# A change to a kernel

A Trainium2 kernel in raw Bass. Each change is traced through the code before it is run; then its result is given, and at the end why.

## The inputs

The reference program's inputs, by name, type and shape:

~~~text
x: float32 [4, 256, 256]
ctx_512: float32 [4, 256, 64]
L0_attn_Wv: float32 [256, 256]
L0_attn_Wg: float32 [256, 256]
L0_attn_bg: float32 [256]
L0_attn_Wq: float32 [256, 256]
L0_attn_bq: float32 [256]
L0_attn_Wo: float32 [256, 256]
L0_xattn_W_k: float32 [64, 64]
L0_xattn_b_k: float32 [64]
L0_xattn_ln_gamma: float32 [256]
L0_xattn_ln_beta: float32 [256]
L0_ffn_router_w: float32 [256, 8]
L0_ffn_gate_w: float32 [8, 256, 256]
L0_ffn_up_w: float32 [8, 256, 256]
L0_ffn_down_w: float32 [8, 256, 256]
L0_ffn_shared_gate_w: float32 [256, 256]
L0_ffn_shared_up_w: float32 [256, 256]
L0_ffn_shared_down_w: float32 [256, 256]
~~~

## The kernel

This version passes the check below. Parts that the changes do not touch are left out, as marked.

~~~python
from contextlib import ExitStack
import concourse.bass as bass
from concourse import mybir
from concourse.alu_op_type import AluOpType as ALU
ACT = mybir.ActivationFunctionType
AX = mybir.AxisListType
F32 = mybir.dt.float32
F32R = mybir.dt.float32r
BF16 = mybir.dt.bfloat16
U32 = mybir.dt.uint32
I32 = mybir.dt.int32
P = 128
LN_EPS = 1e-5
SIM_EPS = 1e-6
DECAY = 0.95
PE_ORDER = """
# ... lines 17 to 40 stand in the diff
    turned1_lo:1 memory:0 centre_kv:0 centre_kv:1 residual2:0 turned1_lo:2 memory:1 sim_stats:0
    turned1_lo:3 residual2:1 sim_scale:0 memory:2 residual3:0 sim_stats:1 residual2:2 sim_scale:1
    memory:3 turned3_lo:0 sim_stats:2 residual3:1 residual2:3 route:0 sim_scale:2 shared_hidden:0
    turned3_lo:1 sim_stats:3 residual3:2 route:1 sim_scale:3 destination:0 destination:1 residual3:3
    turned3_lo:2 shared_hidden:1 route:2 shared_add:0 turned3_lo:3 destination:2 route:3
    destination:3 shared_hidden:2 shared_add:1 slot_table:3 shared_hidden:3 shared_add:2
# ... lines 47 to 59 stand in the diff
        name, _, n = item.partition(":")
        yield name, int(n)
def decoder_kernel(nc, x, ctx_in, Wv, Wg, bg, Wq, bq, Wo, W_k, b_k, gamma, beta,
                   router_w, gate_w, up_w, down_w, sh_gate_w, sh_up_w, sh_down_w, out):
    B, S, D = x.shape
    C = ctx_in.shape[2]
    E = router_w.shape[1]
    KT = D // P
    TB = S // P
    NT = B * TB
    N = B * S
    NS = (N + E * (P - 1)) // P
# ... lines 72 to 80 left out
    TILE_RING = 2 * KT
# ... lines 82 to 86 left out
    with ExitStack() as ctx:
        def sb(name, shape, dt=F32):
            return ctx.enter_context(nc.sbuf_tensor(name, shape, dt))
        def bank(name):
            return ctx.enter_context(nc.psum_tensor(name, [P, 512], F32))
        def sem(name):
            return ctx.enter_context(nc.semaphore(name))
# ... lines 94 to 100 stand in the diff
        xT3_hi = sb("xT3_hi", [P, 2, KT, S], F32R)
        xT3_lo = sb("xT3_lo", [P, 2, KT, S], F32R)
# ... lines 103 to 110 stand in the diff
        dn_hi = sb("dn_hi", [P, E, KT, D], F32R)
        dn_lo = sb("dn_lo", [P, E, KT, D], F32R)
        kvT_all = sb("kvT_all", [C, B, S])
        kv_rows = sb("kv_rows", [P, B, KT, C])
# ... lines 115 to 121 left out
        ez = sb("ez", [P, TB, S])
        hs = xn1
# ... lines 124 to 132 left out
        ident = sb("ident", [P, P])
        below = sb("below", [P, P], BF16)
        ones = sb("ones", [P, P], BF16)
        expo = sb("expo", [P, TB])
# ... lines 137 to 143 stand in the diff
        io_s = sb("io_s", [1, NS])
        bn = sb("bn", [P, 4, B, TB, 6])
        mv = sb("mv", [P, 4, B, TB, 2])
        vareps = sb("vareps", [P, 4, B, TB])
        rstd = sb("rstd", [P, 4, B, TB])
        shift = sb("shift", [P, 4, B, TB])
        eps_row = sb("eps_row", [P, B, TB])
        nmax = sb("nmax", [P, B, TB])
        ssum = sb("ssum", [P, B, TB])
        rsum = sb("rsum", [P, B, TB])
# ... lines 154 to 159 stand in the diff
        dest_f = sb("dest_f", [P, NT])
        dest = sb("dest", [P, NT], U32)
# ... lines 162 to 171 left out
        xg = xs
        xgT_hi, xgT_lo = xT1_hi[:, :, :, 0:P], xT1_lo[:, :, :, 0:P]
        hT_hi, hT_lo = xT1_hi[:, :, :, P:2 * P], xT1_lo[:, :, :, P:2 * P]
        rh = tg
        ry = tq[:, :, :, :].rearrange("p b k s -> p (b k) s")
        bT, bU, bG, bQ, bV, bO, bS, bM = [bank(n) for n in ("bT", "bU", "bG", "bQ", "bV", "bO", "bS", "bM")]
# ... lines 178 to 188 stand in the diff
            spare += n
            return bT[0:1, spare - n:spare]
        ntile, tile_s, te_f, offset = ps_row(E), ps_row(NS), ps_row(NS), ps_row(NS)
        psX, psH, psGU, psY = [psT, psS], [psU, psM], [bG, bQ], [psV, psO]
        x_in = [sem(f"x_in{b}") for b in range(B)]
        small_in = {n: sem(f"{n}_in") for n in ("wk", "ctx", "bk", "bias", "wo", "gamma", "beta", "rw", "shd")}
        stage_in = [sem(f"stage_in{r}") for r in range(RING)]
        unit_hi, proj_lo, unit_lo = sem("unit_hi"), sem("proj_lo"), sem("unit_lo")
        ident_raw, ident_made, below_raw, consts_made = sem("ident_raw"), sem("ident_made"), sem("below_raw"), sem("consts_made")
        dve_consts, rows_raw, rows_ready, pad_made = sem("dve_consts"), sem("rows_raw"), sem("rows_ready"), sem("pad_made")
        half_bias, rw_split = sem("half_bias"), sem("rw_split")
        KINDS = LN1, LN2, SIM, LN3 = range(4)
        bn_raw, stats, eps_added, rstd_made, negated, shift_made = ([sem(f"{n}{kind}") for kind in KINDS] for n in
                                                           ("bn_raw", "stats", "eps_added", "rstd_made", "negated", "shift_made"))
# ... lines 203 to 213 stand in the diff
                                               for n in ("ctx_t", "ctxT_made", "kv_done", "kvT_made"))
        kv_rows_done, kv_rows_made = sem("kv_rows_done"), sem("kv_rows_made")
        kv_mean_made, kv_centred, eps_row_made = sem("kv_mean_made"), [sem(f"kv_centred{h}") for h in range(2)], sem("eps_row_made")
# ... lines 217 to 223 stand in the diff
        down_done, y_made = sem("down_done"), sem("y_made")
        added = [sem(f"added{r}") for r in range(TILE_RING)]
# ... lines 226 to 232 stand in the diff
                      (rows(down_w[e]), dn_hi[:, e], dn_lo[:, e])]
        SHARED_LO = 2
# ... lines 235 to 240 left out
        def pad_regions(queue, engine, first, last):
# ... lines 242 to 244 left out
            for e in range(first, last):
                queue.dma_start(x_sorted[bass.ds(count[e - first] + e * REGION, P), :], pad[:, :]).then_inc(padded, 16)
        block = ctx.enter_context(nc.Block())
        @block.sync
        def _(sp):
            def load_x(b):
                sp.dma_start(res[:, b * TB:(b + 1) * TB, :], x[b].rearrange("(t p) d -> p t d", p=P)).then_inc(x_in[b], 16)
# ... lines 252 to 260 left out
            def load(name, dst, src, scattered_words=False):
                sp.dma_start(dst, src, allow_slow_non_contiguous=scattered_words).then_inc(small_in[name], 16)
# ... lines 263 to 278 left out
            sp.wait_ge(pad_made, 1)
            sp.dma_start(x_sorted[E * REGION:E * REGION + P, :], pad[:, :]).then_inc(padded, 16)
            for n in range(PROJ, len(units)):
                load_unit(n)
# ... lines 283 to 289 stand in the diff
            pad_regions(sp, mybir.EngineType.SP, 0, E // 2)
            def first_rows(s, n):
                _, values = nc.values_load_multi_w_load_instructions(
                    tr[0:1, bass.ds(s, n)], engines=[mybir.EngineType.SP], min_val=0, max_val=E * REGION,
                    skip_runtime_bounds_check_because="slot_table's rows start a tile of a region or the padding behind them")
                return values
            def load_rows(r, row):
                sp.dma_start(xg[:, r, :], x_sorted[bass.ds(row, P), :]).then_inc(xg_in[r], 16)
            sp.wait_ge(table_made, 1)
# ... lines 299 to 304 stand in the diff
                store_base(b)
            with sp.Fori(0, NS // TILE_RING - 1) as i:
                row = first_rows(i * TILE_RING + TILE_RING, TILE_RING)
                for q in range(TILE_RING):
                    sp.wait_ge(tx_done, i * TILE_RING + (q + 1))
                    sp.wait_ge(tid_made, i * TILE_RING + (q + 1))
                    load_rows(q, row[q])
            row = first_rows(NS - NS % TILE_RING, NS % TILE_RING)
            for q in range(NS % TILE_RING):
                sp.wait_ge(tx_done, NS - NS % TILE_RING - TILE_RING + q + 1)
                sp.wait_ge(tid_made, NS - NS % TILE_RING - TILE_RING + q + 1)
                load_rows(q, row[q])
        @block.gpsimd
        def _(pool):
            g = nc.gpsimd
            g.memset(ident[:, :], 0.0).then_inc(ident_raw, 1)
            g.memset(expo[:, :], -0.5).then_inc(ident_raw, 1)
# ... lines 322 to 335 left out
            def sim_eps(b):
                pool.wait_ge(stats[LN2], b + 1)
                g.tensor_scalar(eps_row[:, b, :], mv[:, LN2, b, :, 1], SIM_EPS / SIM_SCALE ** 2, LN_EPS * SIM_EPS / SIM_SCALE ** 2,
                                ALU.mult, ALU.add).then_inc(eps_row_made, 1)
            def rsqrt(kind, b):
                pool.wait_ge(stats[kind], b + 1)
                if kind == SIM:
                    pool.wait_ge(eps_row_made, b + 1)
                    g.tensor_tensor(vareps[:, kind, b, :], mv[:, kind, b, :, 1], eps_row[:, b, :], ALU.add).then_inc(eps_added[kind], 1)
                else:
                    g.tensor_scalar(vareps[:, kind, b, :], mv[:, kind, b, :, 1], LN_EPS, None, ALU.add).then_inc(eps_added[kind], 1)
                if kind != SIM and (kind, b) != (LN1, 0):
                    g.tensor_scalar(shift[:, kind, b, :], mv[:, kind, b, :, 0], -1.0, None, ALU.mult).then_inc(negated[kind], 1)
                pool.wait_ge(eps_added[kind], b + 1)
                g.tensor_tensor(rstd[:, kind, b, :], vareps[:, kind, b, :], expo[:, :], ALU.pow).then_inc(rstd_made[kind], 1)
                if kind != SIM and (kind, b) != (LN1, 0):
                    pool.wait_ge(negated[kind], b + 1 if kind != LN1 else b)
# ... lines 353 to 372 stand in the diff
            def weight_lo(n):
                pool.wait_ge(unit_hi, n + 1)
                g.tensor_tensor(units[n][2], stage[:, n % RING], f32(units[n][1]), ALU.subtract).then_inc(unit_lo, 1)
# ... lines 376 to 383 stand in the diff
                pool.wait_ge(tid_made, s + 1)
                pool.wait_ge(y_made, s + 1)
                g.indirect_dma_start(out_rows, bass.IndirectOffsetOnAxis(tid[:, s:s + 1], 0), ry[:, s % TILE_RING, :], None,
                                     bounds_check=N - 1, oob_is_err=False, compute_op=ALU.add).then_inc(added[s % TILE_RING], 16)
            pool.wait_ge(base_out, 16 * B)
            for s in range(NS):
                add_rows(s)
            for r in range(TILE_RING):
                pool.wait_ge(added[r], 16 * ((NS - r + TILE_RING - 1) // TILE_RING))
        @block.scalar
        def _(act):
            a = nc.scalar
            def normalise(kind, b, dst, made):
                act.wait_ge(shift_made[kind], b + 1 if kind != LN1 else b)
                for i in range(TB):
                    last = a.activation(dst[:, i, :], res[:, b * TB + i, :], ACT.Identity, bias=shift[:, kind, b, i:i + 1],
                                        scale=rstd[:, kind, b, i:i + 1])
                last.then_inc(sm[made], 1)
            def norm1(b):
                if b == 1:
                    act.wait_ge(sm["xn1_made"], 1)
# ... lines 405 to 415 stand in the diff
            def turned_wk(_):
                act.wait_ge(wk_t, 1)
                a.copy(wkT[:, :], bM[0:C, 0:C]).then_inc(wkT_made, 1)
            def turned_ctx(h):
                act.wait_ge(ctx_t[h], 1)
                if h == 0:
                    act.wait_ge(rows_ready, 1)
                a.copy(xs[0:C, 2 * h:2 * h + 2, 0:S], (psO, psS)[h][0:C]).then_inc(ctxT_made[h], 1)
            def kv_bias(h):
                act.wait_ge(kv_done[h], 1)
                act.wait_ge(small_in["bk"], 16)
                for i in range(2):
                    last = a.activation(kvT(2 * h + i), (psU, psM)[h][0:C, i, :], ACT.Identity, bias=bk[:, :],
                                        accum_out=kv_sum[:, 2 * h + i:2 * h + i + 1])
                last.then_inc(kvT_made[h], 1)
            def turned_kv(_):
                act.wait_ge(kv_rows_done, 1)
                a.copy(kv_rows[:, :, :, :], ps_kv).then_inc(kv_rows_made, 1)
            def mixed(b):
# ... lines 435 to 438 left out
            def turned1_hi(b):
# ... lines 440 to 449 left out
            def gate_tanh(b):
# ... lines 451 to 456 left out
            def query_tanh(b):
# ... lines 458 to 462 left out
                last.then_inc(sm["tq_made"], 1)
            def turned2(b):
# ... lines 465 to 467 left out
                a.copy(xT2[:, b % 2], psU).then_inc(sm["xT2_made"], 1)
            def softmax_exp(b):
                act.wait_ge(sm["z_made"], b + 1)
                if b >= 1:
                    act.wait_ge(sm["x3_made"], b * TB)
                for i in range(TB):
                    last = a.activation(ez[:, i, :], z[:, i, :], ACT.Exp, bias=nmax[:, b, i:i + 1],
                                        scale=-1.0, accum_out=ssum[:, b, i:i + 1])
                last.then_inc(sm["exp_made"], 1)
# ... lines 477 to 504 stand in the diff
                    halve_biases()
                    halved = True
                if (name, n) == ("shared_tanh", B - 1):
# ... lines 508 to 511 left out
            def rows_hi(s, r, reused):
# ... lines 513 to 515 left out
                a.copy(xgT_hi[:, r], psX[r][:, :, 0:P]).then_inc(xg_hi_made, 1)
            def tile_tanh(s, r, reused):
# ... lines 518 to 524 stand in the diff
                    act.wait_ge(down_done, s - 1)
                a.copy(hT_hi[:, r], psH[r][:, :, 0:P]).then_inc(hT_hi_made, 1)
            def result(s, r, q, n):
# ... lines 528 to 534 stand in the diff
            rows_hi(2, 0, True)
            for s in range(NS + 1):
                if s + 1 < NS:
# ... lines 538 to 547 left out
        def _(dve):
# ... lines 549 to 555 left out
            def statistics(kind, b, tile, updated=None):
                for i in range(TB):
                    if updated:
                        dve.wait_ge(sm[updated], b * TB + i + 1)
                    v.bn_stats(bn[:, kind, b, i, :], tile(i)).then_inc(bn_raw[kind], 1)
                for i in range(TB):
                    dve.wait_ge(bn_raw[kind], b * TB + i + 1)
                    last = v.bn_aggr(mv[:, kind, b, i, :], bn[:, kind, b, i, :])
                last.then_inc(stats[kind], 1)
# ... lines 565 to 567 left out
            def norm1(b):
# ... lines 569 to 573 left out
            def weight_lo(n):
# ... lines 575 to 578 left out
                v.tensor_tensor(xT1_lo[:, b % 2], psT, f32(xT1_hi[:, b % 2]), ALU.subtract).then_inc(sm["xT1_lo_made"], 1)
            def turned3_lo(b):
                dve.wait_ge(sm["xT3_hi_made"], b + 1)
                v.tensor_tensor(xT3_lo[:, b % 2], psM, f32(xT3_hi[:, b % 2]), ALU.subtract).then_inc(sm["xT3_lo_made"], 1)
# ... lines 583 to 600 left out
                    v.scalar_tensor_tensor(res[:, t, :], psO[:, i, :], MEM_SCALE, res[:, t, :], ALU.mult, ALU.add).then_inc(sm["x2_made"], 1)
# ... lines 602 to 612 left out
            def sim_scale(b):
# ... lines 614 to 616 left out
                dve.wait_ge(rstd_made[SIM], b + 1)
# ... lines 618 to 622 left out
                if b >= 1:
                    dve.wait_ge(sm["exp_made"], b)
                for i in range(TB):
                    last = v.tensor_tensor_reduce(z[:, i, :], psS[:, i, :], bet[:, :], -1.0, LARGE, ALU.add, ALU.min,
                                                  nmax[:, b, i:i + 1])
                last.then_inc(sm["z_made"], 1)
            def residual3(b):
# ... lines 630 to 640 stand in the diff
                v.tensor_reduce(mx[:, b, :], ps_lg, AX.X, ALU.max).then_inc(sm["mx_made"], 1)
                dve.wait_ge(sm["mx_made"], n)
# ... lines 643 to 645 left out
                last.then_inc(sm["cand_made"], 1)
                dve.wait_ge(sm["cand_made"], n)
                v.tensor_reduce(idx[:, :], ps_lg, AX.X, ALU.min).then_inc(sm["idx_made"], 1)
                dve.wait_ge(sm["idx_made"], n)
                v.tensor_tensor(onehot[:, b * TB:(b + 1) * TB, :], ps_lg, idx[:, :].unsqueeze(2).to_broadcast([P, TB, E]),
                                ALU.is_equal).then_inc(sm["onehot_made"], 1)
            def destination(b):
                n = b + 1
                tiles = slice(b * TB, (b + 1) * TB)
# ... lines 655 to 657 left out
                v.tensor_tensor(ps_rank, ps_rank, io_reg[:, :, :], ALU.add).then_inc(sm["row_made"], 1)
                dve.wait_ge(sm["row_made"], n)
                v.tensor_tensor(row_e[:, :, :], ps_rank, onehot[:, tiles, :], ALU.mult).then_inc(sm["row_picked"], 1)
# ... lines 661 to 663 left out
                v.tensor_copy(dest[:, tiles], dest_f[:, tiles]).then_inc(sm["dest_made"], 1)
            def slot_table(_):
                step = [0]
                dve.wait_ge(sm["rank_done"], B)
# ... lines 668 to 678 left out
                link(v.tensor_tensor(cmp_s[:, :, :], cmp_s[:, :, :], ntile.unsqueeze(1).to_broadcast([1, NS, E]), ALU.mult))
                link(v.tensor_reduce(preceding[:, :], cmp_s[:, :, :], AX.X, ALU.add))
                link(v.tensor_tensor(offset, tile_s, preceding[:, :], ALU.subtract))
                link(v.tensor_scalar(tr_f[:, :], offset, float(P), None, ALU.mult))
# ... lines 683 to 698 stand in the diff
                dve.wait_ge(rw_split, 1)
                v.tensor_tensor(rw_lo[:, :, :], rw[:, :, :], f32(rw_hi[:, :, :]), ALU.subtract).then_inc(rw_split, 1)
            steps = {"stats1": stats1, "norm1": norm1, "weight_lo": weight_lo, "turned1_lo": turned1_lo,
# ... lines 702 to 705 left out
            for name, n in steps_of(DVE_ORDER):
                steps[name](n)
                if (name, n) == ("memory", 0):
                    split_router()
            def hidden(s, r):
# ... lines 711 to 720 stand in the diff
                v.tensor_tensor(hT_lo[:, r], psH[r][:, :, 0:P], f32(hT_hi[:, r]), ALU.subtract).then_inc(hT_lo_made, 1)
            rows_lo(0, 0, 0)
# ... lines 723 to 744 left out
        def _(pe):
            T = nc.tensor
            def product(out_ap, pairs):
                terms = [(a, c) for a, _, c, _ in pairs] + [(b, c) for _, b, c, _ in pairs] + [(a, d) for a, _, _, d in pairs]
                for i, (l, r) in enumerate(terms):
                    last = T.matmul(out_ap, l, r, start=(i == 0), stop=(i == len(terms) - 1))
                return last
            def turn(ps, rows_of, done):
                for i in range(TB):
                    for k in range(KT):
                        last = T.transpose(ps[:, k, i * P:(i + 1) * P], rows_of[:, i, k * P:(k + 1) * P], ident[:, :])
                last.then_inc(sm[done], 1)
            def turn1(b):
# ... lines 758 to 760 left out
                if b >= 1:
                    pe.wait_ge(sm["xT1_lo_made"], b)
                turn(psT, xn1[:, b % 2], "t1_done")
            def turn2(b):
                pe.wait_ge(sm["x2_made"], (b + 1) * TB)
                if b == 0:
                    pe.wait_ge(kvT_made[0], 1)
                else:
# ... lines 769 to 780 stand in the diff
                pe.wait_ge(sm["xT1_lo_made"], b + 1)
                if b >= 1:
                    pe.wait_ge(sm[read], b)
# ... lines 784 to 786 left out
                last.then_inc(sm[done], 1)
            def turn_wk(_):
                pe.wait_ge(small_in["wk"], 16)
                pe.wait_ge(ident_made, 1)
                T.transpose(bM[0:C, 0:C], wk_nat[:, :], ident[0:C, 0:C]).then_inc(wk_t, 1)
# ... lines 792 to 811 left out
            def recall(b):
# ... lines 813 to 823 left out
            def context_mix(b):
# ... lines 825 to 829 left out
            def similarity(b):
# ... lines 831 to 833 left out
                else:
                    pe.wait_ge(sm["z_made"], b)
                for i in range(TB):
                    last = T.matmul(psS[:, i, :], mixT[:, b % 2, i * P:(i + 1) * P], kvT(b), start=True, stop=True)
                last.then_inc(sm["sim_done"], 1)
            def router(b):
# ... lines 840 to 851 stand in the diff
                pe.wait_ge(dve_consts, 2)
                pe.wait_ge(sm["onehot_made"], b + 1)
                if b == 0:
                    pe.wait_ge(sm["xT1_lo_made"], B)
# ... lines 856 to 861 left out
                for i in range(1, TB):
                    for t in range(first, first + i):
                        last = T.matmul(ps_rank[:, i, :], ones[:, :], onehot[:, t, :], start=False, stop=True)
                if b == B - 1:
# ... lines 866 to 888 stand in the diff
                                        start=(k == 0), stop=(k == KT - 1))
                last.then_inc(sm["sd_done"], 1)
            steps = {"turn1": turn1, "turn2": turn2, "turn3": turn3, "turn_wk": turn_wk, "turn_ctx": turn_ctx,
                     "kv": kv, "turn_kv": turn_kv, "context_mix": context_mix, "recall": recall, "similarity": similarity,
# ... lines 893 to 901 stand in the diff
            def rows_turn(s, r, q, loads, reused):
                pe.wait_ge(xg_in[q], loads * 16)
# ... lines 904 to 913 left out
            def gate_up(s, r, e, reused):
                pe.wait_ge(xg_lo_made, s + 1)
                if reused:
                    pe.wait_ge(rh_made, s - 1)
                product(psGU[r][:, :], [(xgT_hi[:, r, k, :], xgT_lo[:, r, k, :], gu_hi[:, e, k, :], gu_lo[:, e, k, :])
                                        for k in range(KT)]).then_inc(gu_done, 1)
            def hidden_turn(s, r, reused):
                pe.wait_ge(rh_made, s + 1)
# ... lines 922 to 926 left out
            def down(s, r, e, reused):
                pe.wait_ge(hT_lo_made, s + 1)
                if reused:
                    pe.wait_ge(y_made, s - 1)
                product(psY[r][:, 0, :], [(hT_hi[:, r, k, :], hT_lo[:, r, k, :], dn_hi[:, e, k, :], dn_lo[:, e, k, :])
                                          for k in range(KT)]).then_inc(down_done, 1)
            pe.wait_ge(table_made, 1)
            e = experts(0, NS)
# ... lines 935 to 945 stand in the diff
                if s < NS:
                    hidden_turn(s, s % 2, s >= 2)
                if s >= 1 and s != NS - 1:
# ... lines 949 to 973 left out
~~~

## The check

Each version is built for the chip and then run in the instruction-level simulator with its race detector on. The run must end, and the outputs must be finite and agree with the reference within bounds. A version can fail by a data race, a semaphore race, a deadlock, NaN or inf, wrong values, a read of memory that it has not written, or a refusal by the build. The simulator fills memory that was never written with NaN and refuses most reads of bytes that still belong to an earlier tile.

## Change 1, to the kernel above

~~~diff
--- before.py
+++ after.py
@@ -17,24 +17,24 @@
     turn1:0 turn_wk:0 turn_ctx:0 turn_ctx:1 gate:0 query:0 value:0 turn1:1 kv:0 kv:1 query:1 gate:1
     recall:0 turn1:2 turn_kv:0 turn2:0 value:1 context_mix:0 gate:2 similarity:0 turn1:3 recall:1
     query:2 turn2:1 value:2 context_mix:1 gate:3 similarity:1 recall:2 query:3 turn2:2 value:3
-    context_mix:2 turn3:0 similarity:2 recall:3 router:0 shared_up:0 turn2:3 router_turn:0
-    shared_gate:0 context_mix:3 turn3:1 similarity:3 router:1 rank:0 shared_gate:1 router_turn:1
-    shared_down:0 rank:1 shared_up:1 turn3:2 router:2 router_turn:2 shared_gate:2 turn3:3 rank:2
-    shared_up:2 router:3 router_turn:3 rank:3 shared_down:1 shared_gate:3 shared_up:3 shared_down:2
-    shared_down:3
+    context_mix:2 turn3:0 similarity:2 recall:3 router:0 turn2:3 shared_gu:0 context_mix:3 turn3:1
+    similarity:3 router:1 rank:0 shared_turn:0 shared_down:0 rank:1 shared_gu:1 turn3:2 router:2
+    turn3:3 rank:2 shared_gu:2 router:3 rank:3 shared_turn:1 shared_down:1 shared_gu:3 shared_turn:2
+    shared_down:2 shared_turn:3 shared_down:3
 """.split()
 ACT_ORDER = """
     weight_hi:0 weight_hi:1 turned1_hi:0 weight_hi:2 turned_ctx:0 gate_tanh:0 turned_ctx:1 norm1:1
     query_tanh:0 turned_wk:0 turned1_hi:1 weight_hi:3 norm1:2 weight_hi:4 kv_bias:0 kv_bias:1
     weight_hi:5 weight_hi:6 weight_hi:7 gate_tanh:1 turned1_hi:2 turned2:0 turned_kv:0 query_tanh:1
-    weight_hi:8 mixed:0 weight_hi:9 norm1:3 weight_hi:10 gate_tanh:2 turned1_hi:3 weight_hi:11
-    weight_hi:12 weight_hi:13 turned2:1 weight_hi:14 query_tanh:2 softmax_exp:0 mixed:1 weight_hi:15
-    weight_hi:16 weight_hi:17 weight_hi:18 gate_tanh:3 query_tanh:3 turned2:2 norm3:0 weight_hi:19
-    mixed:2 turned3_hi:0 softmax_exp:1 weight_hi:20 router_copy:0 weight_hi:21 turned2:3
-    score_tanh:0 norm3:1 shared_tanh:0 mixed:3 weight_hi:22 turned3_hi:1 softmax_exp:2 router_copy:1
-    score_tanh:1 norm3:2 softmax_exp:3 turned3_hi:2 shared_tanh:1 weight_hi:23 router_copy:2
-    weight_hi:24 norm3:3 turned3_hi:3 weight_hi:25 weight_hi:26 router_copy:3 score_tanh:2
-    weight_hi:27 weight_hi:28 shared_tanh:2 score_tanh:3 shared_tanh:3
+    weight_hi:8 mixed:0 centred:0 weight_hi:9 norm1:3 weight_hi:10 gate_tanh:2 turned1_hi:3
+    weight_hi:11 weight_hi:12 weight_hi:13 turned2:1 weight_hi:14 query_tanh:2 softmax_exp:0 mixed:1
+    centred:1 weight_hi:15 weight_hi:16 weight_hi:17 weight_hi:18 gate_tanh:3 query_tanh:3 turned2:2
+    squares:0 weight_hi:19 mixed:2 centred:2 turned3_hi:0 softmax_exp:1 weight_hi:20 weight_hi:21
+    turned2:3 score_tanh:0 squares:1 shared_tanh:0 shared_turned:0 mixed:3 centred:3 weight_hi:22
+    turned3_hi:1 softmax_exp:2 score_tanh:1 squares:2 softmax_exp:3 turned3_hi:2 shared_tanh:1
+    shared_turned:1 weight_hi:23 weight_hi:24 squares:3 turned3_hi:3 weight_hi:25 weight_hi:26
+    score_tanh:2 weight_hi:27 weight_hi:28 shared_tanh:2 shared_turned:2 score_tanh:3 shared_tanh:3
+    shared_turned:3
 """.split()
 DVE_ORDER = """
     stats1:0 norm1:0 weight_lo:0 weight_lo:1 turned1_lo:0 weight_lo:2 stats1:1 stats1:2 stats1:3
@@ -47,13 +47,13 @@
     shared_add:3
 """.split()
 POOL_ORDER = """
-    rstd1:0 rstd1:1 rstd1:2 rstd1:3 weight_lo:3 weight_lo:4 weight_lo:5 weight_lo:6 sim_eps:0
-    weight_lo:7 weight_lo:8 weight_lo:9 weight_lo:10 sim_rstd:0 weight_lo:11 weight_lo:12 sim_eps:1
-    weight_lo:13 weight_lo:14 weight_lo:15 weight_lo:16 sim_rstd:1 rstd3:0 weight_lo:17 weight_lo:18
-    weight_lo:19 sim_eps:2 sim_rstd:2 rstd3:1 weight_lo:20 scale_rows:0 weight_lo:21 weight_lo:22
-    sim_eps:3 sim_rstd:3 rstd3:2 scale_rows:1 scatter:0 rstd3:3 weight_lo:23 weight_lo:24 scatter:1
-    scale_rows:2 scatter:2 scale_rows:3 scatter:3 weight_lo:25 weight_lo:26 weight_lo:27
-    weight_lo:28
+    rstd1:0 rstd1:1 rstd1:2 rstd1:3 weight_lo:3 weight_lo:4 weight_lo:5 weight_lo:6 centre:0
+    sim_eps:0 weight_lo:7 weight_lo:8 weight_lo:9 weight_lo:10 sim_rstd:0 weight_lo:11 weight_lo:12
+    centre:1 sim_eps:1 weight_lo:13 weight_lo:14 weight_lo:15 weight_lo:16 sim_rstd:1 rstd3:0
+    weight_lo:17 weight_lo:18 weight_lo:19 centre:2 sim_eps:2 sim_rstd:2 rstd3:1 weight_lo:20
+    row_meta:0 weight_lo:21 weight_lo:22 centre:3 sim_eps:3 sim_rstd:3 rstd3:2 row_meta:1 scatter:0
+    rstd3:3 weight_lo:23 weight_lo:24 scatter:1 row_meta:2 scatter:2 row_meta:3 scatter:3
+    weight_lo:25 weight_lo:26 weight_lo:27 weight_lo:28
 """.split()
 def steps_of(order):
     for item in order:
@@ -94,7 +94,7 @@
         res = sb("res", [P, NT, D])
         xs = sb("xs", [P, NT, W])
         xn1 = sb("xn1", [P, 2, TB, D])
-        xn3 = sb("xn3", [P, 2, TB, D])
+        hrow = sb("hrow", [P, 2, TB, D])
         xT1_hi = sb("xT1_hi", [P, 2, KT, S], F32R)
         xT1_lo = sb("xT1_lo", [P, 2, KT, S], F32R)
         xT2 = sb("xT2", [P, 2, KT, S])
@@ -103,8 +103,8 @@
         gqv_hi = sb("gqv_hi", [P, PROJ, KT, D], F32R)
         gqv_lo = sb("gqv_lo", [P, PROJ, KT, D], F32R)
         wo = sb("wo", [P, KT, D])
-        shw_hi = sb("shw_hi", [P, 2, KT, D], F32R)
-        shw_lo = sb("shw_lo", [P, 2, KT, D], F32R)
+        shw_hi = sb("shw_hi", [P, KT, 2 * D], F32R)
+        shw_lo = sb("shw_lo", [P, KT, 2 * D], F32R)
         shd = sb("shd", [P, KT, D])
         gu_hi = sb("gu_hi", [P, E, KT, 2 * D], F32R)
         gu_lo = sb("gu_lo", [P, E, KT, 2 * D], F32R)
@@ -137,7 +137,6 @@
         rw = sb("rw", [P, KT, E])
         rw_hi = sb("rw_hi", [P, KT, E], F32R)
         rw_lo = sb("rw_lo", [P, KT, E], F32R)
-        lgT = sb("lgT", [E, S])
         io_e8 = sb("io_e8", [P, TB, E])
         io_reg = sb("io_reg", [P, TB, E])
         io_k = sb("io_k", [P, E, NT])
@@ -154,6 +153,10 @@
         mx = sb("mx", [P, B, TB])
         sct = sb("sct", [P, B, TB])
         score = sb("score", [P, B, TB])
+        ssq = sb("ssq", [P, B, TB])
+        half_r2 = sb("half_r2", [P, B, TB])
+        minus_m = sb("minus_m", [P, B, TB])
+        meta = sb("meta", [P, NS, 3])
         idx = sb("idx", [P, TB])
         onehot = sb("onehot", [P, NT, E], BF16)
         row_e = sb("row_e", [P, TB, E])
@@ -178,11 +181,11 @@
         def halves(b):
             return b[:, :].rearrange("p (k n) -> p k n", k=2)
         psT, psU, psG, psQ, psV, psO, psS, psM = [halves(b) for b in (bT, bU, bG, bQ, bV, bO, bS, bM)]
-        ps_lgT = bM[0:E, 0:S]
-        ps_lg = bM[:, S:S + TB * E].rearrange("p (t e) -> p t e", e=E)
+        ps_lg = bT[:, P:P + TB * E].rearrange("p (t e) -> p t e", e=E)
         ps_rank = bT[:, 0:TB * E].rearrange("p (t e) -> p t e", e=E)
         ps_count = bT[:, TB * E:TB * E + E]
         ps_kv = bS[:, :].rearrange("p (b k c) -> p b k c", b=B, c=C)
+        unused = bT[:, S:2 * S]
         spare = 2 * TB * E
         def ps_row(n):
             nonlocal spare
@@ -203,11 +206,11 @@
         names = ("xn1_made", "t1_done", "xT1_hi_made", "xT1_lo_made", "g_done", "q_done", "v_done",
                  "tg_made", "tq_made", "stored", "scanned", "loaded", "o_done",
                  "x2_made", "t2_done", "xT2_made", "mix_done", "mixT_made", "sim_done", "scaled",
-                 "z_made", "exp_made", "rsum_made", "x3_made", "xn3_made",
-                 "t3_done", "xT3_hi_made", "xT3_lo_made", "lgT_done", "lgT_copied", "lg_done", "lg_copied",
-                 "mx_made", "sct_made", "score_made", "xs_made", "cand_made", "idx_made", "onehot_made",
+                 "z_made", "exp_made", "rsum_made", "centred", "x3_made", "squared",
+                 "t3_done", "xT3_hi_made", "xT3_lo_made", "lg_done",
+                 "minus_made", "mean_made", "mx_made", "sct_made", "score_made", "scale_made", "meta_made", "half_r2_made", "cand_made", "idx_made", "onehot_made",
                  "rank_done", "row_made", "row_picked", "dest_summed", "dest_made",
-                 "shg_done", "shu_done", "th_made", "ht_made", "h_made", "sd_done", "base_made")
+                 "shared_done", "th_made", "ht_made", "h_made", "hs_done", "hs_made", "sd_done", "base_made")
         sm = {n: sem(n) for n in names}
         wk_t, wkT_made = sem("wk_t"), sem("wkT_made")
         ctx_t, ctxT_made, kv_done, kvT_made = ([sem(f"{n}{h}") for h in range(2)]
@@ -217,7 +220,7 @@
         table_step, counts_made, table_made = sem("table_step"), sem("counts_made"), sem("table_made")
         base_out, padded, scattered = sem("base_out"), sem("padded"), sem("scattered")
         xg_in = [sem(f"xg_in{r}") for r in range(TILE_RING)]
-        tid_made = sem("tid_made")
+        tid_made, meta_copied = sem("tid_made"), sem("meta_copied")
         tx_done, xg_hi_made, xg_lo_made = sem("tx_done"), sem("xg_hi_made"), sem("xg_lo_made")
         gu_done, rth_made, rt_made, rh_made = sem("gu_done"), sem("rth_made"), sem("rt_made"), sem("rh_made")
         th_done, hT_hi_made, hT_lo_made = sem("th_done"), sem("hT_hi_made"), sem("hT_lo_made")
@@ -226,7 +229,7 @@
         def rows(w):
             return w.rearrange("(k p) n -> p k n", p=P)
         units = [(rows(w), gqv_hi[:, i], gqv_lo[:, i]) for i, w in enumerate((Wg, Wq, Wv))]
-        units += [(rows(w), shw_hi[:, i], shw_lo[:, i]) for i, w in enumerate((sh_gate_w, sh_up_w))]
+        units += [(rows(w), shw_hi[:, :, i * D:(i + 1) * D], shw_lo[:, :, i * D:(i + 1) * D]) for i, w in enumerate((sh_gate_w, sh_up_w))]
         for e in range(E):
             units += [(rows(gate_w[e]), gu_hi[:, e, :, 0:D], gu_lo[:, e, :, 0:D]),
                       (rows(up_w[e]), gu_hi[:, e, :, D:2 * D], gu_lo[:, e, :, D:2 * D]),
@@ -283,7 +286,7 @@
                 if n == RING:
                     load("shd", shd[:, :, :], rows(sh_down_w))
             def store_base(b):
-                sp.wait_ge(sm["base_made"], b + 1)
+                sp.wait_ge(sm["base_made"], (b + 1) * TB)
                 sp.dma_start(out_rows[b * S:(b + 1) * S, :].rearrange("(t p) d -> p t d", p=P),
                              res[:, b * TB:(b + 1) * TB, :]).then_inc(base_out, 16)
             sp.wait_ge(counts_made, 1)
@@ -299,6 +302,7 @@
             row = first_rows(0, TILE_RING)
             sp.wait_ge(padded, 16 * (E + 1))
             sp.wait_ge(scattered, 16 * NT)
+            sp.wait_ge(sm["base_made"], TILE_RING)
             for q in range(TILE_RING):
                 load_rows(q, row[q])
             for b in range(B):
@@ -353,20 +357,35 @@
                     pool.wait_ge(rstd_made[kind], b + 1)
                     g.tensor_tensor(shift[:, kind, b, :], shift[:, kind, b, :], rstd[:, kind, b, :],
                                     ALU.mult).then_inc(shift_made[kind], 1)
-            def scale_rows(b):
+            def centre(b):
+                pool.wait_ge(stats[LN2], b + 1)
+                if b == 0:
+                    pool.wait_ge(rows_ready, 1)
+                g.tensor_scalar(minus_m[:, b, :], mv[:, LN2, b, :, 0], -1.0, -1.0 / S, ALU.mult, ALU.add).then_inc(sm["minus_made"], 1)
+                for i in range(TB):
+                    last = g.tensor_scalar(xs[:, b * TB + i, D + 3:D + 4], mv[:, LN2, b, i, 0:1], 1.0 / S, None, ALU.add)
+                last.then_inc(sm["mean_made"], 1)
+            def rstd3(b):
+                pool.wait_ge(sm["squared"], (b + 1) * TB)
+                g.tensor_scalar(vareps[:, LN3, b, :], ssq[:, b, :], 4.0 / D, 4.0 * LN_EPS, ALU.mult, ALU.add).then_inc(eps_added[LN3], 1)
+                pool.wait_ge(eps_added[LN3], b + 1)
+                g.tensor_tensor(rstd[:, LN3, b, :], vareps[:, LN3, b, :], expo[:, :], ALU.pow).then_inc(rstd_made[LN3], 1)
+                pool.wait_ge(rstd_made[LN3], b + 1)
+                g.tensor_tensor(half_r2[:, b, :], rstd[:, LN3, b, :], rstd[:, LN3, b, :], ALU.mult).then_inc(sm["half_r2_made"], 1)
+            def row_meta(b):
+                tiles = slice(b * TB, (b + 1) * TB)
                 pool.wait_ge(sm["sct_made"], b + 1)
+                pool.wait_ge(rstd_made[LN3], b + 1)
                 g.tensor_scalar(score[:, b, :], sct[:, b, :], 0.5, 0.5, ALU.mult, ALU.add).then_inc(sm["score_made"], 1)
                 pool.wait_ge(sm["score_made"], b + 1)
-                if b == 0:
-                    pool.wait_ge(kv_done[0], 1)
-                    pool.wait_ge(kv_done[1], 1)
-                for i in range(TB):
-                    last = g.tensor_scalar(xs[:, b * TB + i, 0:D], xn3[:, b % 2, i, :], score[:, b, i:i + 1], 1.0, ALU.mult, ALU.mult)
-                last.then_inc(sm["xs_made"], 1)
+                pool.wait_ge(rows_ready, 1)
+                g.tensor_tensor(xs[:, tiles, D + 1], score[:, b, :], rstd[:, LN3, b, :], ALU.mult).then_inc(sm["scale_made"], 1)
+                pool.wait_ge(sm["scale_made"], b + 1)
+                g.tensor_tensor(xs[:, tiles, D + 2], xs[:, tiles, D + 1], xs[:, tiles, D + 1], ALU.mult).then_inc(sm["meta_made"], 1)
             def scatter(b):
                 pool.wait_ge(sm["dest_made"], b + 1)
-                pool.wait_ge(sm["xs_made"], b + 1)
-                pool.wait_ge(rows_ready, 1)
+                pool.wait_ge(sm["meta_made"], b + 1)
+                pool.wait_ge(sm["mean_made"], b + 1)
                 for t in range(b * TB, (b + 1) * TB):
                     g.indirect_dma_start(x_sorted, bass.IndirectOffsetOnAxis(dest[:, t:t + 1], 0), xs[:, t, :], None,
                                          bounds_check=E * REGION - 1, oob_is_err=False).then_inc(scattered, 16)
@@ -376,8 +395,8 @@
             steps = {"rstd1": lambda b: rsqrt(LN1, b),
                      "sim_eps": sim_eps,
                      "sim_rstd": lambda b: rsqrt(SIM, b),
-                     "rstd3": lambda b: rsqrt(LN3, b),
-                     "scale_rows": scale_rows, "scatter": scatter, "weight_lo": weight_lo}
+                     "centre": centre, "rstd3": rstd3,
+                     "row_meta": row_meta, "scatter": scatter, "weight_lo": weight_lo}
             for name, n in steps_of(POOL_ORDER):
                 steps[name](n)
             def add_rows(s):
@@ -405,11 +424,23 @@
                 if b >= 2:
                     act.wait_ge(sm["t1_done"], b - 1)
                 normalise(LN1, b, xn1[:, b % 2], "xn1_made")
-            def norm3(b):
-                if b >= 2:
-                    act.wait_ge(sm["t3_done"], b - 1)
-                    act.wait_ge(sm["xs_made"], b - 1)
-                normalise(LN3, b, xn3[:, b % 2], "xn3_made")
+            def centred(b):
+                act.wait_ge(sm["minus_made"], b + 1)
+                act.wait_ge(sm["x2_made"], (b + 1) * TB)
+                if b == 0:
+                    act.wait_ge(kv_done[0], 1)
+                    act.wait_ge(kv_done[1], 1)
+                for i in range(TB):
+                    last = a.activation(xs[:, b * TB + i, 0:D], res[:, b * TB + i, :], ACT.Identity, bias=minus_m[:, b, i:i + 1])
+                last.then_inc(sm["centred"], 1)
+            def squares(b):
+                act.wait_ge(sm["x3_made"], (b + 1) * TB)
+                if b == 0:
+                    act.wait_ge(sm["xT1_lo_made"], B)
+                for i in range(TB):
+                    if b * TB + i >= 1:
+                        act.wait_ge(sm["squared"], b * TB + i)
+                    a.activation(unused, xs[:, b * TB + i, 0:D], ACT.Square, accum_out=ssq[:, b, i:i + 1]).then_inc(sm["squared"], 1)
             def weight_hi(n):
                 act.wait_ge(stage_in[n % RING], 16 * (n // RING + 1))
                 a.copy(units[n][1], stage[:, n % RING]).then_inc(unit_hi, 1)
@@ -477,28 +508,33 @@
             def turned3_hi(b):
                 act.wait_ge(sm["t3_done"], b + 1)
                 if b >= 2:
-                    act.wait_ge(sm["lgT_done"], b - 1)
-                    act.wait_ge(sm["shg_done"], b - 1)
-                    act.wait_ge(sm["shu_done"], b - 1)
+                    act.wait_ge(sm["lg_done"], b - 1)
+                    act.wait_ge(sm["shared_done"], (b - 1) * TB)
                 a.copy(xT3_hi[:, b % 2], psM).then_inc(sm["xT3_hi_made"], 1)
-            def router_copy(b):
-                act.wait_ge(sm["lgT_done"], b + 1)
-                if b >= 1:
-                    act.wait_ge(sm["lg_done"], b)
-                a.copy(lgT[:, :], ps_lgT).then_inc(sm["lgT_copied"], 1)
             def score_tanh(b):
                 act.wait_ge(sm["mx_made"], b + 1)
-                a.activation(sct[:, b, :], mx[:, b, :], ACT.Tanh, scale=0.5).then_inc(sm["sct_made"], 1)
+                act.wait_ge(rstd_made[LN3], b + 1)
+                for i in range(TB):
+                    last = a.activation(sct[:, b, i:i + 1], mx[:, b, i:i + 1], ACT.Tanh, scale=rstd[:, LN3, b, i:i + 1])
+                last.then_inc(sm["sct_made"], 1)
             def shared_tanh(b):
-                act.wait_ge(sm["shg_done"], b + 1)
+                act.wait_ge(rstd_made[LN3], b + 1)
+                if b >= 2:
+                    act.wait_ge(sm["hs_done"], b - 1)
+                for i in range(TB):
+                    act.wait_ge(sm["shared_done"], b * TB + i + 1)
+                    a.activation(hrow[:, b % 2, i, :], psGU[i][:, 0:D], ACT.Tanh,
+                                 scale=rstd[:, LN3, b, i:i + 1]).then_inc(sm["th_made"], 1)
+            def shared_turned(b):
+                act.wait_ge(sm["hs_done"], b + 1)
                 if b >= 2:
                     act.wait_ge(sm["sd_done"], b - 1)
-                a.activation(hs[:, b % 2], psG, ACT.Tanh, scale=0.5).then_inc(sm["th_made"], 1)
-            steps = {"norm1": norm1, "norm3": norm3, "weight_hi": weight_hi, "turned_wk": turned_wk, "turned_ctx": turned_ctx, "kv_bias": kv_bias,
+                a.copy(hs[:, b % 2], psO).then_inc(sm["hs_made"], 1)
+            steps = {"norm1": norm1, "centred": centred, "squares": squares, "weight_hi": weight_hi, "turned_wk": turned_wk, "turned_ctx": turned_ctx, "kv_bias": kv_bias,
                      "turned_kv": turned_kv, "mixed": mixed, "turned1_hi": turned1_hi, "gate_tanh": gate_tanh,
                      "query_tanh": query_tanh, "turned2": turned2, "softmax_exp": softmax_exp,
-                     "turned3_hi": turned3_hi, "router_copy": router_copy, "score_tanh": score_tanh,
-                     "shared_tanh": shared_tanh}
+                     "turned3_hi": turned3_hi, "score_tanh": score_tanh,
+                     "shared_tanh": shared_tanh, "shared_turned": shared_turned}
             halved = False
             for name, n in steps_of(ACT_ORDER):
                 if name in ("gate_tanh", "query_tanh") and not halved:
@@ -518,7 +554,8 @@
                 act.wait_ge(gu_done, s + 1)
                 if reused:
                     act.wait_ge(th_done, s - 1)
-                a.activation(rh[:, r, :], psGU[r][:, 0:D], ACT.Tanh, scale=0.5).then_inc(rth_made, 1)
+                act.wait_ge(meta_copied, s + 1)
+                a.activation(rh[:, r, :], psGU[r][:, 0:D], ACT.Tanh, scale=meta[:, s, 0:1]).then_inc(rth_made, 1)
             def hidden_hi(s, r, reused):
                 act.wait_ge(th_done, s + 1)
                 if reused:
@@ -528,7 +565,7 @@
                 act.wait_ge(down_done, s + 1)
                 if n is not None:
                     act.wait_ge(added[q], n * 16)
-                a.mul(ry[:, q, :], psY[r][:, 0, :], 0.5).then_inc(y_made, 1)
+                a.activation(ry[:, q, :], psY[r][:, 0, :], ACT.Identity, bias=meta[:, s, 2:3], scale=meta[:, s, 1:2]).then_inc(y_made, 1)
             rows_hi(0, 0, False)
             rows_hi(1, 1, False)
             tile_tanh(0, 0, False)
@@ -630,11 +667,11 @@
                 dve.wait_ge(sm["exp_made"], b + 1)
                 v.reciprocal(rsum[:, b, :], ssum[:, b, :]).then_inc(sm["rsum_made"], 1)
                 dve.wait_ge(sm["rsum_made"], b + 1)
+                dve.wait_ge(sm["centred"], b + 1)
                 for i in range(TB):
                     t = b * TB + i
-                    v.scalar_tensor_tensor(res[:, t, :], ez[:, i, :], rsum[:, b, i:i + 1], res[:, t, :],
+                    v.scalar_tensor_tensor(xs[:, t, 0:D], ez[:, i, :], rsum[:, b, i:i + 1], xs[:, t, 0:D],
                                            ALU.mult, ALU.add).then_inc(sm["x3_made"], 1)
-                statistics(LN3, b, lambda i: res[:, b * TB + i, :], "x3_made")
             def route(b):
                 n = b + 1
                 dve.wait_ge(sm["lg_done"], n)
@@ -683,16 +720,20 @@
                 v.tensor_scalar(te[:, :], te_f, E - 1.0, None, ALU.min)
                 v.scalar_tensor_tensor(tr[:, :], te_f, float(REGION), tr_f[:, :], ALU.mult, ALU.add).then_inc(table_made, 1)
             def shared_hidden(b):
-                h = hs[:, b % 2]
-                dve.wait_ge(sm["th_made"], b + 1)
-                v.scalar_tensor_tensor(h, h, 1.0, psG, ALU.add, ALU.mult).then_inc(sm["ht_made"], 1)
-                dve.wait_ge(sm["ht_made"], b + 1)
-                dve.wait_ge(sm["shu_done"], b + 1)
-                v.tensor_tensor(h, h, psQ, ALU.mult).then_inc(sm["h_made"], 1)
+                for i in range(TB):
+                    n = b * TB + i + 1
+                    h = hrow[:, b % 2, i, :]
+                    dve.wait_ge(sm["th_made"], n)
+                    v.scalar_tensor_tensor(h, h, 1.0, psGU[i][:, 0:D], ALU.add, ALU.mult).then_inc(sm["ht_made"], 1)
+                    dve.wait_ge(sm["ht_made"], n)
+                    v.scalar_tensor_tensor(h, h, 2.0, psGU[i][:, D:2 * D], ALU.mult, ALU.mult).then_inc(sm["h_made"], 1)
             def shared_add(b):
-                rows_b = res[:, b * TB:(b + 1) * TB, :]
                 dve.wait_ge(sm["sd_done"], b + 1)
-                v.scalar_tensor_tensor(rows_b, psV, 0.5, rows_b, ALU.mult, ALU.add).then_inc(sm["base_made"], 1)
+                dve.wait_ge(sm["half_r2_made"], b + 1)
+                for i in range(TB):
+                    t = b * TB + i
+                    v.scalar_tensor_tensor(res[:, t, :], psV[:, i, :], half_r2[:, b, i:i + 1], xs[:, t, 0:D],
+                                           ALU.mult, ALU.add).then_inc(sm["base_made"], 1)
             def split_router():
                 dve.wait_ge(small_in["rw"], 16)
                 v.tensor_copy(rw_hi[:, :, :], rw[:, :, :]).then_inc(rw_split, 1)
@@ -711,10 +752,11 @@
                 dve.wait_ge(rth_made, s + 1)
                 v.scalar_tensor_tensor(rh[:, r, :], rh[:, r, :], 1.0, psGU[r][:, 0:D], ALU.add, ALU.mult).then_inc(rt_made, 1)
                 dve.wait_ge(rt_made, s + 1)
-                v.tensor_tensor(rh[:, r, :], rh[:, r, :], psGU[r][:, D:2 * D], ALU.mult).then_inc(rh_made, 1)
+                v.scalar_tensor_tensor(rh[:, r, :], rh[:, r, :], 2.0, psGU[r][:, D:2 * D], ALU.mult, ALU.mult).then_inc(rh_made, 1)
             def rows_lo(s, r, q):
                 dve.wait_ge(xg_hi_made, s + 1)
                 v.tensor_tensor(xgT_lo[:, r], psX[r][:, :, 0:P], f32(xgT_hi[:, r]), ALU.subtract).then_inc(xg_lo_made, 1)
+                v.tensor_copy(meta[:, bass.ds(s, 1), :], xg[:, q:q + 1, D + 1:D + 4]).then_inc(meta_copied, 1)
                 v.tensor_copy(tid[:, bass.ds(s, 1)], xg[:, q, D:D + 1].bitcast(U32)).then_inc(tid_made, 1)
             def hidden_lo(s, r):
                 dve.wait_ge(hT_hi_made, s + 1)
@@ -769,12 +811,12 @@
                     pe.wait_ge(sm["mixT_made"], b)
                 turn(psU, res[:, b * TB:(b + 1) * TB, :], "t2_done")
             def turn3(b):
-                pe.wait_ge(sm["xn3_made"], b + 1)
+                pe.wait_ge(sm["x3_made"], (b + 1) * TB)
                 if b == 0:
                     pe.wait_ge(kvT_made[1], 1)
                 else:
-                    pe.wait_ge(sm["onehot_made"], b)
-                turn(psM, xn3[:, b % 2], "t3_done")
+                    pe.wait_ge(sm["xT3_lo_made"], b)
+                turn(psM, xs[:, b * TB:(b + 1) * TB, 0:D], "t3_done")
             def project(b, w, ps, done, read):
                 pe.wait_ge(proj_lo, w + 1)
                 pe.wait_ge(sm["xT1_hi_made"], b + 1)
@@ -840,12 +882,13 @@
                 pe.wait_ge(rw_split, 2)
                 pe.wait_ge(sm["xT3_hi_made"], b + 1)
                 pe.wait_ge(sm["xT3_lo_made"], b + 1)
-                product(ps_lgT, [(rw_hi[:, k, :], rw_lo[:, k, :], xT3_hi[:, b % 2, k, :], xT3_lo[:, b % 2, k, :])
-                                 for k in range(KT)]).then_inc(sm["lgT_done"], 1)
-            def router_turn(b):
-                pe.wait_ge(sm["lgT_copied"], b + 1)
-                for i in range(TB):
-                    last = T.transpose(ps_lg[:, i, :], lgT[:, i * P:(i + 1) * P], ident[0:E, 0:E])
+                if b == 0:
+                    pe.wait_ge(sm["xT1_lo_made"], B)
+                else:
+                    pe.wait_ge(sm["onehot_made"], b)
+                for i in range(TB):
+                    last = product(ps_lg[:, i, :], [(xT3_hi[:, b % 2, k, i * P:(i + 1) * P], xT3_lo[:, b % 2, k, i * P:(i + 1) * P],
+                                                     rw_hi[:, k, :], rw_lo[:, k, :]) for k in range(KT)])
                 last.then_inc(sm["lg_done"], 1)
             def rank(b):
                 pe.wait_ge(consts_made, 1)
@@ -866,23 +909,34 @@
                     for t in range(NT):
                         last = T.matmul(ps_count, ones[:, :], onehot[:, t, :], start=(t == 0), stop=(t == NT - 1))
                 last.then_inc(sm["rank_done"], 1)
-            def shared(b, w, ps, done, read):
-                pe.wait_ge(unit_lo, w + 1)
+            def shared_gu(b):
+                pe.wait_ge(unit_lo, SHARED_LO)
                 pe.wait_ge(sm["xT3_hi_made"], b + 1)
                 pe.wait_ge(sm["xT3_lo_made"], b + 1)
-                pe.wait_ge(sm[read], B)
-                if b >= 1:
-                    pe.wait_ge(sm["h_made"], b)
-                for m in range(KT):
-                    last = product(ps[:, m, :], [(shw_hi[:, w, k, m * P:(m + 1) * P], shw_lo[:, w, k, m * P:(m + 1) * P],
-                                                  xT3_hi[:, b % 2, k, :], xT3_lo[:, b % 2, k, :]) for k in range(KT)])
-                last.then_inc(sm[done], 1)
+                if b == 0:
+                    pe.wait_ge(sm["tg_made"], B)
+                    pe.wait_ge(sm["tq_made"], B)
+                for i in range(TB):
+                    if b >= 1:
+                        pe.wait_ge(sm["h_made"], (b - 1) * TB + i + 1)
+                    product(psGU[i][:, :], [(xT3_hi[:, b % 2, k, i * P:(i + 1) * P], xT3_lo[:, b % 2, k, i * P:(i + 1) * P],
+                                             shw_hi[:, k, :], shw_lo[:, k, :]) for k in range(KT)]).then_inc(sm["shared_done"], 1)
+            def shared_turn(b):
+                pe.wait_ge(sm["h_made"], (b + 1) * TB)
+                if b == 0:
+                    pe.wait_ge(sm["x2_made"], B * TB)
+                else:
+                    pe.wait_ge(sm["hs_made"], b)
+                for i in range(TB):
+                    for k in range(KT):
+                        last = T.transpose(psO[:, k, i * P:(i + 1) * P], hrow[:, b % 2, i, k * P:(k + 1) * P], ident[:, :])
+                last.then_inc(sm["hs_done"], 1)
             def shared_down(b):
                 pe.wait_ge(small_in["shd"], 16)
-                pe.wait_ge(sm["h_made"], b + 1)
+                pe.wait_ge(sm["hs_made"], b + 1)
                 pe.wait_ge(sm["loaded"], B)
                 if b >= 1:
-                    pe.wait_ge(sm["base_made"], b)
+                    pe.wait_ge(sm["base_made"], b * TB)
                 for i in range(TB):
                     for k in range(KT):
                         last = T.matmul(psV[:, i, :], hs[:, b % 2, k, i * P:(i + 1) * P], shd[:, k, :],
@@ -893,9 +947,8 @@
                      "gate": lambda b: project(b, 0, psG, "g_done", "tg_made"),
                      "query": lambda b: project(b, 1, psQ, "q_done", "tq_made"),
                      "value": lambda b: project(b, 2, psV, "v_done", "loaded"),
-                     "router": router, "router_turn": router_turn, "rank": rank,
-                     "shared_gate": lambda b: shared(b, 0, psG, "shg_done", "tg_made"),
-                     "shared_up": lambda b: shared(b, 1, psQ, "shu_done", "tq_made"),
+                     "router": router, "rank": rank,
+                     "shared_gu": shared_gu, "shared_turn": shared_turn,
                      "shared_down": shared_down}
             for name, n in steps_of(PE_ORDER):
                 steps[name](n)
@@ -935,11 +988,11 @@
             pe.wait_ge(unit_lo, len(units) - PROJ)
             rows_turn(0, 0, 0, 1, False)
             rows_turn(1, 1, 1, 1, False)
-            pe.wait_ge(sm["h_made"], B)
+            pe.wait_ge(sm["h_made"], B * TB)
             gate_up(0, 0, e[0], False)
             rows_turn(2, 0, 2, 1, True)
             gate_up(1, 1, e[1], False)
-            pe.wait_ge(sm["base_made"], B)
+            pe.wait_ge(sm["base_made"], B * TB)
             for s in range(NS + 1):
                 if s == NS - 1:
                     down(s - 1, (s - 1) % 2, e[s - 1], True)
~~~

### Trace

**Step 1. The diff, hunk by hunk.**
- PE_ORDER: `shared_gate`, `shared_up` and `router_turn` go; `shared_gu` and `shared_turn` come.
- ACT_ORDER: adds `centred`, `squares`, `shared_turned`; drops `norm3`, `router_copy`. POOL_ORDER: adds `centre`, `row_meta`; drops `scale_rows`.
- SBUF: `hrow` for `xn3`; `shw_*` becomes [P, KT, 2D]; `lgT` goes; `ssq`, `half_r2`, `minus_m`, `meta` come.
- PSUM: `ps_lg` moves from bM to bT; `unused` is bT columns S:2S.
- Semaphores: `centred`, `squared`, `minus_made`, `mean_made`, `scale_made`, `meta_made`, `half_r2_made`, `shared_done`, `hs_done`, `hs_made`, `meta_copied`.
- Units 3 and 4 write column halves of `shw_*`.
- SP: `base_made` counts tiles; a new wait precedes the first loads.
- Pool: `centre`, `rstd3`, `row_meta`, `scatter`. ACT: `centred`, `squares`, `turned3_hi`, `score_tanh`, `shared_tanh`, `shared_turned`, `tile_tanh`, `result`.
- DVE: `residual3`, `shared_hidden`, `shared_add`, `hidden`, `rows_lo`. PE: `turn3`, `router`, `shared_gu`, `shared_turn`, `shared_down`, loop entry.

**Step 2. Sizes.** The steps run b = 0..3, so B = 4. `halves` views a 512-column bank as two halves of S, so S = 256, TB = 2, KT = 2, D = 256 and NT = 8. 29 units give 5 + 3E = 29, so E = 8. NS = (1024 + 1016) // 128 = 15. `spare` starts at 32 and ends at 32 + 8 + 45 = 85. `ps_lg` takes columns 128..143 and `unused` takes 256..511, so no columns overlap.

**Step 3. Algebra.** `rstd3` gives q = (4·ssq/D + 4eps)^-0.5, half of the true rstd. Is the row centred? `minus_m` is -m - 1/S, and softmax adds mean 1/D with S = D, so the mean is zero. The true shared term is 2·q²·(1+t)·g·u. `shared_hidden` supplies the 2 and `half_r2` supplies q². The expert path uses score·q and its square, and `result` adds m + 1/S as its bias. The values are consistent.

**Step 4. xs.** `centred(0)` waits for both `kv_done` counts, so the ctx data in tiles 0..3 has been read. `residual3` waits `centred` b+1. `scatter` waits `meta_made`, which follows `rstd_made[LN3]`, `squared` and `x3_made`. The loads into xg = xs wait for all scatters and for `base_made` ≥ 4, which covers tiles 0..3 read by `shared_add`. W is set on a line left out; whether it reaches D + 4 cannot be seen.

**Step 5. Buffer reuse.** `shared_gu(b)` on bank i waits `h_made` (b-1)·2 + i + 1, after DVE's last read of that bank. `shared_tanh(2)` waits `hs_done` ≥ 1, which frees `hrow` slot 0. `shared_turned(2)` waits `sd_done` ≥ 1, which frees hs slot 0. `turned3_hi(2)` waits `lg_done` 1 and `shared_done` 2. `shared_turn(0)` waits `x2_made` 8 before taking psO. Each of these counts matches its increments.

**Step 6. Operands.** `shared_gu` writes 512 fp32 columns, one bank. `shared_add` and `shared_hidden` each have one PSUM tensor input. `squares` writes fp32 to PSUM from ScalarE, which is legal.

**Step 7. Bank bT.** Can `squares` meet another engine there? `squares(1)` waits `x3_made` 4 and earlier `squared` counts. DVE's `route(0)` reads `ps_lg` after `residual3(1)`. No printed wait separates the two. The Trainium skill's PSUM page says that accesses by two engines to one bank and quadrant collide even at disjoint columns. This is a possible bank conflict, depending on timing. Likewise `router(2)` waits only for `onehot_made` 2 among the DVE counts on bT, while `destination(1)` works on `ps_rank` later on DVE.

**Step 8. Do the three orders still make progress?** ACT runs `mixed:0 centred:0`. Pool's `centre:0` follows `weight_lo:6`, which needs `unit_hi` 7, supplied by `weight_hi:6` earlier on ACT. `centred:1` needs Pool past `weight_lo:12`, and ACT has issued `weight_hi:14`. `squares:0` needs `residual3:0`, which needs `centred` 1 and `softmax_exp:0`, both earlier on ACT. `centred:2` needs Pool past `rstd3:0`, supplied by `squares:0`, and past `weight_lo:19`, supplied by `weight_hi:19`. Up to here nothing printed blocks.

**Step 9. The next stretch of ACT.** The order reads `turned2:3 score_tanh:0 squares:1 shared_tanh:0 shared_turned:0 mixed:3 centred:3 weight_hi:22 turned3_hi:1`. `turned2:3` is fed by PE's `turn2:3`, and `shared_tanh:0` by `shared_gu:0`, directly after it. Then `shared_turned(0)` executes `act.wait_ge(sm["hs_done"], b + 1)`, a wait for 1.

Who raises `hs_done`? Only `shared_turn`, by `last.then_inc(sm["hs_done"], 1)`. PE's order is `shared_gu:0 context_mix:3 turn3:1 similarity:3 router:1 rank:0 shared_turn:0`. So PE must first pass `router(1)`, whose printed line is `pe.wait_ge(sm["xT3_hi_made"], b + 1)`, a wait for 2.

Who raises `xT3_hi_made` to 2? Only ACT's `turned3_hi(1)`, and it stands after `shared_turned:0`. `turned3_hi:0` is the only earlier one, so the count stays at 1.

**Step 10. Can anything break that cycle?** ACT's program issues its steps from `steps_of(ACT_ORDER)` in list order, and PE's does the same with PE_ORDER. A wait stops its own instruction stream, so ACT never reaches `turned3_hi:1`. PE's freedom to pull LDWEIGHTS ahead does not pass a sequencer wait. No other engine increments `hs_done` or `xT3_hi_made`. `similarity:3` probably stops PE earlier on `mixT_made`, fed by `mixed:3`; that line is left out and is not needed. DVE and Pool then stall behind `turned3_hi:1` and `weight_hi:22`.

**Step 11. Loop tail, briefly.** `tile_tanh` waits `meta_copied` s+1, raised right after `xg_lo_made`. `load_rows` reuse waits `tid_made`, issued on DVE after the meta copy. These would hold, but the run does not get that far.

**Step 12. Ranking.** The cycle ACT `shared_turned:0` → PE `shared_turn:0` → PE `router:1` → ACT `turned3_hi:1` → ACT `shared_turned:0` exists on every schedule. The bT bank overlap is only possible, and depends on timing and on what the detector counts. The forecast is a deadlock.

Verdict before the run: it deadlocks (chance of passing: 3 in 100).

### Result

The version failed with a data race.

~~~text
PsumBankConflict: PSUM bank conflict (core 0): Activation WRITE(bT) and the earlier DVE READ(bT) both use PSUM bank 0, partitions 0-31, and nothing orders them: the earlier instruction is DVE instruction #121 and engine Activation is only synchronized with DVE instructions through #118.
Prior Instruction I-1337 : DVE TensorReduce wait:S[cand_made]>=1 out=[dt.float32@idx_set:[[2, 128], [1, 2]]] in=[dt.float32@bT_set+128:[[512, 128], [8, 2], [1, 8]]] op=AluOpType.min axis=AxisListType.X  update:S[idx_made]++1
Current Instruction I-797 : ACT Activation wait:S[squared]>=2 out=[dt.float32@bT_set+256:[[512, 128], [1, 256]], dt.float32@ssq_set+2:[[8, 128], [1, 1]]] in=[dt.float32@xs_set+544:[[2176, 128], [1, 256]], 0, 1, 0] func=ActivationFunctionType.Square  update:S[squared]++1
~~~

## Trying a fix

Step 7 found it: I-797 is `squares(1)`, I-1337 `route(0)`'s minimum, DVE #121; Activation knows only #118. Dead `res` rows can take the squares. `rank:0` and `router:3` need bT waits too; ACT_ORDER must break step 10's cycle, its twin at `shared_turned:1`, and `centred:3`/`weight_hi:22`.

~~~diff
--- before.py
+++ after.py
@@ -31,7 +31,7 @@
     centred:1 weight_hi:15 weight_hi:16 weight_hi:17 weight_hi:18 gate_tanh:3 query_tanh:3 turned2:2
     squares:0 weight_hi:19 mixed:2 centred:2 turned3_hi:0 softmax_exp:1 weight_hi:20 weight_hi:21
-    turned2:3 score_tanh:0 squares:1 shared_tanh:0 shared_turned:0 mixed:3 centred:3 weight_hi:22
-    turned3_hi:1 softmax_exp:2 score_tanh:1 squares:2 softmax_exp:3 turned3_hi:2 shared_tanh:1
-    shared_turned:1 weight_hi:23 weight_hi:24 squares:3 turned3_hi:3 weight_hi:25 weight_hi:26
+    turned2:3 score_tanh:0 squares:1 shared_tanh:0 mixed:3 weight_hi:22 centred:3
+    turned3_hi:1 softmax_exp:2 shared_turned:0 score_tanh:1 squares:2 softmax_exp:3 turned3_hi:2 shared_tanh:1
+    weight_hi:23 weight_hi:24 squares:3 turned3_hi:3 shared_turned:1 weight_hi:25 weight_hi:26
     score_tanh:2 weight_hi:27 weight_hi:28 shared_tanh:2 shared_turned:2 score_tanh:3 shared_tanh:3
     shared_turned:3
@@ -186,5 +186,4 @@
         ps_count = bT[:, TB * E:TB * E + E]
         ps_kv = bS[:, :].rearrange("p (b k c) -> p b k c", b=B, c=C)
-        unused = bT[:, S:2 * S]
         spare = 2 * TB * E
         def ps_row(n):
@@ -441,5 +440,5 @@
                     if b * TB + i >= 1:
                         act.wait_ge(sm["squared"], b * TB + i)
-                    a.activation(unused, xs[:, b * TB + i, 0:D], ACT.Square, accum_out=ssq[:, b, i:i + 1]).then_inc(sm["squared"], 1)
+                    a.activation(res[:, b * TB + i, :], xs[:, b * TB + i, 0:D], ACT.Square, accum_out=ssq[:, b, i:i + 1]).then_inc(sm["squared"], 1)
             def weight_hi(n):
                 act.wait_ge(stage_in[n % RING], 16 * (n // RING + 1))
@@ -887,4 +886,6 @@
                 else:
                     pe.wait_ge(sm["onehot_made"], b)
+                if b >= 2:
+                    pe.wait_ge(sm["row_picked"], b)
                 for i in range(TB):
                     last = product(ps_lg[:, i, :], [(xT3_hi[:, b % 2, k, i * P:(i + 1) * P], xT3_lo[:, b % 2, k, i * P:(i + 1) * P],
@@ -894,5 +895,5 @@
                 pe.wait_ge(consts_made, 1)
                 pe.wait_ge(dve_consts, 2)
-                pe.wait_ge(sm["onehot_made"], b + 1)
+                pe.wait_ge(sm["onehot_made"], max(b + 1, 2))
                 if b == 0:
                     pe.wait_ge(sm["xT1_lo_made"], B)
~~~

Activation no longer writes bT during routing. `centred`, then `x3_made`, order the last reads of `res` before the squares; `half_r2_made` orders `shared_add` after them. No SBUF is added. `rank:0` now waits for `route:1`, and `router:3` for `destination:2`; both precede their dependants on DVE. The reordered ACT steps have suppliers. Likely risks are left-out waits around `rank` and `turned2`, or a later fault in the tile loop. Chance of passing: 72 in 100.

The patched version passed the check.

The run confirms that squares in `res` clear the race and that the new ACT order ends with right values; it was not run on a chip. The patch cures the fault. It gives up any overlap of `rank:0` with `route:1` and of `router:3` with `destination:2` up to its `row_picked`; these waits, untested alone, rest partly on left-out lines of `rank` and `destination`. `squares(0)`'s `xT1_lo_made` wait could now go.

## Why change 1 failed

The rule comes from the message and the PSUM page of the Trainium skill: two engines may not use one bank and quadrant together, even at disjoint columns. Before the change `ps_lg` lay in bM, `turn3` waited for `onehot_made`, and no squares were written to bT.

A chip would be harmed when the accesses overlap: the page reports `PSUM_COLLISION` and wrong data for the colliding reader, here the min reduce.

The trace in hindsight. Step 7 named the right steps, `squares(1)` and `route(0)`, but its "No printed wait separates the two" is too wide: `score_tanh:0`, ahead of `squares:1` on ACT, waits for `mx_made` 1, so the max reduce is ordered and only the later reads and writes of `route(0)` are not. It left the conflict to timing, and step 12 ranked it as "only possible". The checker needs missing order, not bad timing, and `squares:1` stands before `shared_turned:0` on ACT, so the conflict is met first. Reading the two in ACT_ORDER would have shown this.

The cycle of steps 9 and 10 holds on the printed lines, though the failing run stopped before it. The patched version lacks it: `shared_turned:0` now follows `turned3_hi:1`. It follows `softmax_exp:2` as well, because `rank:0` now waits for `route:1`, which stands after `residual3:2` on DVE. The same fault at `shared_turned:1`, ahead of `turned3_hi:3`, went unnamed in the trace and is moved too.

Step 8 stopped before another cycle: Pool has `weight_lo:22` before `centre:3`, while ACT had `centred:3` before `weight_hi:22`. The patched version swaps the two on ACT.

Step 7 also erred on `router(2)`: it waits for `xT3_lo_made` 3 too, and `turned3_lo:2` follows `destination:1` on DVE. The pairs to name were `rank:0` with `route:1` and `router:3` with `destination:2`, which no printed wait separated. Step 2's test of disjoint columns settles overlap, not bank use.

To carry over. When an access is put in a PSUM bank and quadrant that another engine uses, look for what orders it before or after each of that engine's accesses there, even at other columns and even if the output is discarded. Treat an unordered pair that the run reaches as a failure, and place it in issue order before ranking it against a deadlock.
